# A change to a kernel

A Trainium2 kernel in raw Bass. Each change is traced through the code before it is run; then its result is given, and at the end why.

## The inputs

From the reference program:

~~~python
kernel_name = 'mk_seq_preln_d1_jaxref_r8_412ad1'
_drawn_inputs = setup_inputs
def setup_inputs(seed: int=0):
    np.random.seed(seed)
    _w = jnp.asarray
    def _L0_attn_setup():
        import jax, jax.numpy as jnp
        import numpy as np
        HIDDEN = 256
        N_HEADS = 16
        HEAD_DIM = HIDDEN // N_HEADS
        def rotate_half(x):
            x1, x2 = jnp.split(x, 2, axis=-1)
            return jnp.concatenate([-x2, x1], axis=-1)
        key = jax.random.key(seed)
        k0, k1, k2, k3, k4 = jax.random.split(key, 5)
        B, S = (1, 256)
        scale = 1.0 / np.sqrt(HIDDEN)
        return {'hidden_states': jax.random.normal(k0, (B, S, HIDDEN), dtype=jnp.float32), 'Wq': jax.random.normal(k1, (HIDDEN, HIDDEN), dtype=jnp.float32) * scale, 'Wk': jax.random.normal(k2, (HIDDEN, HIDDEN), dtype=jnp.float32) * scale, 'Wv': jax.random.normal(k3, (HIDDEN, HIDDEN), dtype=jnp.float32) * scale, 'Wo': jax.random.normal(k4, (HIDDEN, HIDDEN), dtype=jnp.float32) * scale, 'gate': jnp.zeros((1, N_HEADS, 1, 1), dtype=jnp.float32)}
    _L0_attn_in = _L0_attn_setup()
    def _L0_ffn_setup():
        import jax, jax.numpy as jnp
        import numpy as np
        B, S, H, F, E, K = (2, 128, 256, 688, 8, 2)
        key = jax.random.key(seed)
        k0, k1, k2, k3, k4 = jax.random.split(key, 5)
        x = jax.random.normal(k0, (B, S, H), dtype=jnp.float32)
        router_w = jax.random.normal(k1, (E, H), dtype=jnp.float32) * 0.02
        gate_w = jax.random.normal(k2, (E, F, H), dtype=jnp.float32) * 0.02
        up_w = jax.random.normal(k3, (E, F, H), dtype=jnp.float32) * 0.02
        down_w = jax.random.normal(k4, (E, H, F), dtype=jnp.float32) * 0.02
        return {'x': x, 'router_w': router_w, 'gate_w': gate_w, 'up_w': up_w, 'down_w': down_w}
    _L0_ffn_in = _L0_ffn_setup()
    _d = {'L0_attn_hidden_states': _L0_attn_in['hidden_states'], 'L0_attn_Wq': _L0_attn_in['Wq'], 'L0_attn_Wk': _L0_attn_in['Wk'], 'L0_attn_Wv': _L0_attn_in['Wv'], 'L0_attn_Wo': _L0_attn_in['Wo'], 'L0_attn_gate': _L0_attn_in['gate'], 'L0_ffn_router_w': _L0_ffn_in['router_w'], 'L0_ffn_gate_w': _L0_ffn_in['gate_w'], 'L0_ffn_up_w': _L0_ffn_in['up_w'], 'L0_ffn_down_w': _L0_ffn_in['down_w']}
    _x0 = _d['L0_attn_hidden_states']
    _d['L0_attn_hidden_states'] = jax.random.normal(jax.random.fold_in(jax.random.key(seed), 1), (1, 1024, 256), dtype=_x0.dtype)
    del _x0
    return _d
def setup_inputs(seed=0):
    import zlib
    import numpy as np
    out = dict(_drawn_inputs(seed))
    spreads = {'L0_attn_gate': (0.0, 0.8)}
    factors = {'L0_ffn_router_w': 3.276,
     'L0_ffn_gate_w': 2.879,
     'L0_ffn_up_w': 2.855,
     'L0_ffn_down_w': 2.86}
    for name, (base, spread) in spreads.items():
        noise = np.random.default_rng([zlib.crc32(name.encode()), seed]).standard_normal(out[name].shape)
        drawn = base * np.exp(spread * noise) if base else spread * noise
        out[name] = jnp.asarray(drawn.astype(out[name].dtype))
    for name, factor in factors.items():
        out[name] = (out[name] * factor).astype(out[name].dtype)
    return out
~~~

## The kernel

This version passes the check below. Parts that the changes do not touch are left out, as marked.

~~~python
import math
from contextlib import ExitStack
import concourse.bass as bass
from concourse import mybir
from concourse.alu_op_type import AluOpType as ALU
import numpy as np
ACT = mybir.ActivationFunctionType
F32, BF16, U32, I32 = mybir.dt.float32, mybir.dt.bfloat16, mybir.dt.uint32, mybir.dt.int32
AX = mybir.AxisListType
P = 128
T, H, NH = 1024, 256, 16
HD = H // NH
TT, HB = T // P, H // P
HALF = T // 2
E, F, K = 8, 688, 2
FB = [P, P, P, P, 88, 88]
FO = [sum(FB[:i]) for i in range(len(FB))]
FN = F // 2
UR = 32
PER = P // UR
CAP = 2 * P + UR
TILES = [("A", e) for e in range(E)] + [("M", m) for m in range(E // PER)] + [("B", e) for e in range(E)]
MORE = (T - CAP + P - 1) // P
NMORE = 16
NSLOT = (E * T) + P
ROW = H + 3
EPS = 1e-5
NQ = NH // 4
UNITS = 2 * NQ
STEPS = 32
GROUPS = 6
QPART = [0, 0, 1, 1, 0, 2]
KPART = [0, 1, 0, 1, 2, 0]
SROWS = GROUPS * HD
LEAD = 44
PEEL = 11
MINUS_ONES = float(np.array(0xBF80BF80, np.uint32).view(np.float32))
C_ID, C_MASK, C_TRI, C_LTI, C_J, C_IOTA = 0, 128, 256, 384, 448, 456
C_COUNT = C_IOTA + E
C_PAD = C_COUNT + NMORE
C_TOK = C_PAD + 1
C_LIST = C_TOK + TT
NCONST = C_LIST + E
# ... lines 44 to 60 left out
def block_kernel(nc, x_d, w_d, rope_d, const_d, gate_d, router_d, gu_d, dn_d, out_d):
    ctx = ExitStack()
    with ctx:
        WORDS = 53200
        mem = ctx.enter_context(nc.sbuf_tensor("mem", [P, WORDS], F32))
        psum = ctx.enter_context(nc.psum_tensor("psum", [P, 8, 512], F32))
# ... lines 67 to 76 left out
        G = 0
# ... lines 78 to 94 left out
        A = E * HB * 2 * F
# ... lines 96 to 103 left out
        def keep(*shape, dt=F32, parts=P):
            n = int(np.prod(shape))
            n = n if dt != BF16 else (n + 1) // 2
            v = words(at[0], *shape, dt=dt, parts=parts)
            at[0] += n
            return v
# ... lines 110 to 155 left out
        slot = keep(2, K, 4, dt=U32)
# ... lines 157 to 170 left out
        more_i = keep(2, dt=I32)
        meta = keep(2, 3)
        off = keep(3)
        weight_y = keep(4)
        token_y = keep(4, K, dt=U32)
        assert at[0] <= WORDS, at[0]
        at[0] = b_v
        xg = keep(2, ROW)
        xgT = keep(2, HB, P)
        act_g = keep(2, F)
        hid = keep(2, F)
        hidT = keep(2, len(FB), P)
        yt = keep(2, H)
        assert at[0] <= b_end, at[0] - b_end
        ident = const[:, C_ID:C_ID + P]
        parts_d = nc.dram_tensor("parts_d", [2, 3, H, T], BF16).ap()
        xg_d = nc.dram_tensor("xg_d", [NSLOT, ROW], F32).ap()
        sum_d = nc.dram_tensor("sum_d", [T + P, H], F32).ap()
        def sem(name):
            return ctx.enter_context(nc.semaphore(name))
# ... lines 191 to 210 left out
        sct_ps, exp_ready, av_ps, osb_ready, v_staged = (sem(n) for n in
            ("sct_ps", "exp_ready", "av_ps", "osb_ready", "v_staged"))
        oT_ps, oT_read = sem("oT_ps"), sem("oT_read")
# ... lines 214 to 217 left out
        slot_ready, more_ready = sem("slot_ready"), sem("more_ready")
        more_in, more_x_ps, more_x, more_gu, more_silu, more_hid, more_h_ps, more_h, more_y, more_yt, more_taken, more_added, more_done = (
            sem(n) for n in ("more_in", "more_x_ps", "more_x", "more_gu", "more_silu", "more_hid", "more_h_ps", "more_h",
                             "more_y", "more_yt", "more_taken", "more_added", "more_done"))
        sum_init, scattered = sem("sum_init"), [sem("scattered0"), sem("scattered1")]
        gu_in, dn_in = sem("gu_in"), sem("dn_in")
        xg_in = [sem("xg_in0"), sem("xg_in1")]
        xgT_ps, xgT_ready, gu_ps, silu_ready, hid_ready = (sem(n) for n in
            ("xgT_ps", "xgT_ready", "gu_ps", "silu_ready", "hid_ready"))
        hidT_ps, hidT_ready, y_ps, y_ready, y_added = (sem(n) for n in
            ("hidT_ps", "hidT_ready", "y_ps", "y_ready", "y_added"))
        out_done = sem("out_done")
        QK_IDX = [(0, 0), (0, 1), (1, 0), (1, 1)]
        x_v = x_d.rearrange("o (n p) h -> p (o n) h", p=P)
        pv = parts_d.rearrange("w s (b p) t -> w s p b t", p=P)
        banks = lambda i, n: psum[:, i:i + n, :].rearrange("p b c -> p (b c)")
        cols = lambda hf: slice(hf * HALF, (hf + 1) * HALF)
        ALL = STEPS * UNITS
        def attention(eng, steps):
            for t in range(PEEL):
                steps(0, t)
            with eng.Fori(0, NQ // 2) as i:
                for t in range(PEEL, 2 * STEPS + PEEL):
                    steps(i, t)
            for t in range(PEEL, NQ * STEPS):
                steps(NQ // 2, t)
        LW = P + 8
        LIN = [list(range(g, min(g + 3, HB * TT))) for g in range(0, HB * TT, 3)]
        LIN_BANK = [4, 5, 6, 7, 6, 7]
        LIN_STEP = [29, 31, 33, 39, 41, 43]
        def bank(hf, idx):
            return (4, 0, 5, 4, 6, 4, 5, 6)[idx] if hf else 7
        TAIL = ALL - LEAD + 4
        LAST = STEPS * (UNITS - 1)
        TURN, RETURN = 9, 15
        def has_seven(n):
            u, r = n // STEPS, n % STEPS
            return n >= PEEL and n < NQ * STEPS + TURN - 2 and (r >= RETURN or r < TURN - 2)
# ... lines 256 to 268 left out
        def last_in_seven(n, t):
            at = n if isinstance(n, int) else t + 2 * STEPS
            return n - next(d for d in range(at) if at - d < TAIL and RING[at - d] == 7)
        POST = {NQ * STEPS + n: w for n, w in {
# ... lines 273 to 279 left out
        SIDE = {NQ * STEPS + n: w for n, w in {
# ... lines 281 to 286 left out
        def shared(t):
            return TILES[t][0] == "M"
        def experts(t):
            kind, e = TILES[t]
            return range(PER * e, PER * e + PER) if kind == "M" else (e,)
        def loads(t):
            return sum(PER if shared(n) else 1 for n in range(t % 2, t + 1, 2))
        def adds(t):
            return sum(K if shared(n) else 1 for n in range(t + 1))
        def meta_slot(t):
            return 2 + t if t < 2 else t % 2
        def place(i, t):
            return 2 * i + t // STEPS, t % STEPS, 2 * STEPS * i + t
        block = ctx.enter_context(nc.Block())
        @block.sync
        def _(sp):
# ... lines 303 to 355 left out
            def start_sum(hf):
                sp.wait_ge(x2_ready, 2 * hf + 2)
                sp.dma_start(sum_d[hf * HALF:(hf + 1) * HALF].rearrange("(n p) h -> p n h", p=P),
                             x[:, 4 * hf:4 * hf + 4]).then_inc(sum_init, 16)
            def load_xg(t):
                kind, e = TILES[t]
                if kind == "M":
                    for j in range(PER):
                        row = (PER * e + j) * T + 2 * P
                        sp.dma_start(xg[UR * j:UR * j + UR, t % 2], xg_d[row:row + UR, :]).then_inc(xg_in[t % 2], 16)
                else:
                    row = e * T + (P if kind == "B" else 0)
                    sp.dma_start(xg[:, t % 2], xg_d[row:row + P, :]).then_inc(xg_in[t % 2], 16)
            start_sum(0)
            sp.dma_start(sum_d[T:], x[:, 0]).then_inc(sum_init, 16)
            sp.wait_ge(v_staged, UNITS)
            sp.wait_ge(scattered[0], 16 * K * 4)
            load_xg(0)
            load_xg(1)
            for t in range(2, len(TILES)):
                if t == 3:
                    start_sum(1)
                if t == E:
                    sp.wait_ge(scattered[1], 16 * K * 4)
                sp.wait_ge(xgT_ready, t - 1)
                load_xg(t)
            sp.wait_ge(more_ready, 2)
            some = sp.value_load(more_i[0:1, 0:1], min_val=0, max_val=1)
            more = sp.value_load(more_i[0:1, 1:2], min_val=0, max_val=NMORE)
            sp.wait_ge(y_added, 16 * adds(len(TILES) - 1))
            with sp.If(some):
                with sp.Fori(0, NMORE) as i:
                    with sp.If_lt(sp.to_reg(i), more):
                        row = sp.value_load(row_i[0:1, bass.ts(i, 1)], min_val=0, max_val=E * T)
                        sp.dma_start(xg[:, 0], xg_d[bass.ds(row, P), :]).then_inc(more_in, 16)
                        sp.wait_ge(more_added, 16 * i + 16)
                        sp.sem_inc(more_done, 1)
            sp.dma_start(out_d.rearrange("o (p n) h -> p (o n h)", p=P),
                         sum_d[0:T].rearrange("(p n) h -> p (n h)", p=P)).then_inc(out_done, 16)
            sp.wait_ge(out_done, 16)
        @block.gpsimd
        def _(pool):
            pool.memset(e_base, math.e)
# ... lines 399 to 404 left out
            def reciprocal_root(c, n):
                pool.wait_ge(var_ready, n)
                nc.gpsimd.tensor_tensor(rstd[:, c], rstd[:, c], half_c[:, c], ALU.pow).then_inc(rstd_ready, 1)
# ... lines 408 to 451 left out
            def scatter(hf):
                pool.wait_ge(slot_ready, hf + 1)
                for n in range(4):
                    for k in range(K):
                        pool.indirect_dma_start(
                            out=xg_d, out_offset=bass.IndirectOffsetOnAxis(ap=slot[:, hf, k, n:n + 1], axis=0),
                            in_=xn2[:, n, k], in_offset=None).then_inc(scattered[hf], 16)
            def second_exp(hf):
                pool.wait_ge(top_ready, hf + 1)
                nc.gpsimd.tensor_tensor(pw_e, e_base, pw_d, ALU.pow).then_inc(pexp_ready, 1)
# ... lines 462 to 469 left out
            def load_down(chunks):
                for c in chunks:
                    pool.dma_start(dn[0:FB[c], c], dn_d[FO[c]:FO[c] + FB[c]]).then_inc(dn_in, 16)
            def add_y(t):
                if t:
                    pool.wait_ge(y_added, 16 * adds(t - 1))
                pool.wait_ge(y_ready, t + 1)
                for k in range(K if shared(t) else 1):
                    if k:
                        pool.wait_ge(y_added, 16 * adds(t) - 16)
                    pool.indirect_dma_start(
                        out=sum_d, out_offset=bass.IndirectOffsetOnAxis(ap=token_y[:, meta_slot(t), k:k + 1], axis=0),
                        in_=yt[:, t % 2], in_offset=None, compute_op=ALU.add).then_inc(y_added, 16)
            pool.wait_ge(sct_ps, LAST)
            load_down((0, 1, 2, 4))
            pool.wait_ge(sct_ps, ALL)
            load_down((3, 5))
            reciprocal_root(slice(4, 8), 6)
            second_exp(1)
            pool.wait_ge(lg_ps, 2)
            pool.dma_start(gu[:, E - 1], gu_d[:, E - 1]).then_inc(gu_in, 16)
            scatter(1)
            pool.wait_ge(sum_init, 48)
            for t in range(len(TILES)):
                add_y(t)
            pool.wait_ge(more_ready, 2)
            some = pool.value_load(more_i[0:1, 0:1], min_val=0, max_val=1)
            more = pool.value_load(more_i[0:1, 1:2], min_val=0, max_val=NMORE)
            with pool.If(some):
                with pool.Fori(0, NMORE) as i:
                    with pool.If_lt(pool.to_reg(i), more):
                        pool.wait_ge(more_yt, i + 1)
                        pool.sem_inc(more_taken, 1)
                        pool.indirect_dma_start(
                            out=sum_d, out_offset=bass.IndirectOffsetOnAxis(ap=token_y[:, 0, 0:1], axis=0),
                            in_=yt[:, 0], in_offset=None, compute_op=ALU.add).then_inc(more_added, 16)
        @block.scalar
        def _(act):
            act.dma_start(wqkv[:, 0], w_d[:, 0]).then_inc(w_in[0], 16)
            act.dma_start(gate, gate_d.to_broadcast([P, NH])).then_inc(gate_in, 16)
            act.wait_ge(x_in[3], 16)
            act.dma_start(rope, rope_d).then_inc(rope_in, 16)
# ... lines 512 to 543 left out
            def turned_copy(hf, n):
                if n < 2:
                    act.wait_ge(combT_ps, 2 * hf + n + 1)
                    nc.scalar.copy(combT[:, n], psum[:, bank(hf, n)]).then_inc(combT_ready, 1)
                else:
                    act.wait_ge(xn2T_ps, 2 * hf + n - 1)
                    nc.scalar.copy(xn2T[:, n - 2], psum[:, bank(hf, n + 2)]).then_inc(xn2T_ready, 1)
# ... lines 551 to 568 left out
            turned_copy(1, 1)
            def silu(par):
                return nc.scalar.activation(act_g[:, par].rearrange("p (b c) -> p b c", b=2), psum[:, 0:2, 0:FN], ACT.Silu)
            def weigh(par, slot):
                return nc.scalar.activation(yt[:, par], psum[:, 6, 0:H], ACT.Copy,
                                            scale=weight_y[:, slot:slot + 1])
            for t in range(len(TILES) + 1):
                if t < len(TILES):
                    act.wait_ge(gu_ps, t + 1)
                    silu(t % 2).then_inc(silu_ready, 1)
                if t == 0:
                    turned_copy(1, 2)
                    turned_copy(1, 3)
                else:
                    if t > 2:
                        act.wait_ge(y_added, 16 * adds(t - 3))
                    act.wait_ge(y_ps, t)
                    weigh((t - 1) % 2, meta_slot(t - 1)).then_inc(y_ready, 1)
            act.wait_ge(more_ready, 2)
            some = act.value_load(more_i[0:1, 0:1], min_val=0, max_val=1)
            more = act.value_load(more_i[0:1, 1:2], min_val=0, max_val=NMORE)
            with act.If(some):
                with act.Fori(0, NMORE) as i:
                    with act.If_lt(act.to_reg(i), more):
                        act.wait_ge(more_gu, i + 1)
                        silu(0).then_inc(more_silu, 1)
                        act.wait_ge(more_y, i + 1)
                        weigh(0, 0).then_inc(more_yt, 1)
        @block.vector
        def _(dve):
            V = nc.vector
            chain = [0]
            def link(ins):
                chain[0] += 1
                ins.then_inc(dve_step, 1)
                dve.wait_ge(dve_step, chain[0])
            def spreads(lo, hi):
                for n in range(lo, hi):
                    ins = V.bn_aggr(mv[:, n], stat[:, n])
                link(ins)
                V.tensor_scalar(rstd[:, lo:hi], mv[:, lo:hi, 1], EPS, None, ALU.add).then_inc(var_ready, 1)
# ... lines 610 to 706 left out
            def mix(u, qd, hf):
                o = psum[:, 7].rearrange("p (b j c) -> p b j c", b=4, j=4)
                dve.wait_ge(oT_ps, u + 1)
                V.reciprocal(den_r, o[:, :, :, HD]).then_inc(oT_read, 1)
                dve.wait_ge(oT_read, 4 * u + 1)
                om = omg.rearrange("p (q j) -> p q j", q=NQ)[:, qd]
                V.tensor_tensor(den_g, den_r, om.unsqueeze(1).to_broadcast([P, 4, 4]), ALU.mult).then_inc(oT_read, 1)
                dve.wait_ge(oT_read, 4 * u + 2)
                dst = comb.rearrange("p n (q c) -> p q n c", q=NQ)[:, qd]
                V.tensor_tensor(dst.rearrange("p n (j c) -> p n j c", c=HD), o[:, :, :, 0:HD],
                                den_g.unsqueeze(3).to_broadcast([P, 4, 4, HD]), ALU.mult).then_inc(oT_read, 1)
                dve.wait_ge(oT_read, 4 * u + 3)
                src = lin[:, 4 * hf:4 * hf + 4].rearrange("p n (q c) -> p q n c", q=NQ)[:, qd]
                V.tensor_tensor(dst, dst, src, ALU.add).then_inc(oT_read, 1)
            def add_x(hf, n):
                dve.wait_ge(wo_ps, 2 * hf + n + 1)
                c = slice(4 * hf + 2 * n, 4 * hf + 2 * n + 2)
                V.tensor_tensor(x[:, c], x[:, c], psum[:, bank(hf, 2 + n)].rearrange("p (n c) -> p n c", n=2),
                                ALU.add).then_inc(x2_ready, 1)
            def second_stats(hf, n, last=False):
                dve.wait_ge(x2_ready, 2 * hf + n // 2 + 1)
                ins = V.bn_stats(stat[:, 4 * hf + n], x[:, 4 * hf + n])
                if last:
                    link(ins)
            def second_norm(hf, k, n):
                if k == n == 0:
                    dve.wait_ge(rstd_ready, 5 + hf)
                    if hf:
                        dve.wait_ge(scattered[0], 16 * K * 4)
                    else:
                        dve.wait_ge(xg_filled, 16 * (E + 1))
                m = 4 * hf + n
                V.tensor_scalar(xn2[:, n, k, 0:H], x[:, m], mv[:, m, 0:1], rstd[:, m:m + 1],
                                ALU.subtract, ALU.mult).then_inc(xn2_ready, 1)
            def best(hf):
                dve.wait_ge(lg_ps, hf + 1)
                V.tensor_copy(lg, psum[:, bank(hf, 6), 0:4 * E].rearrange("p (n e) -> p n e", e=E)).then_inc(lg_read, 1)
                dve.wait_ge(lg_read, hf + 1)
                for n in range(4):
                    ins = V.max(top[:, n], lg[:, n])
                link(ins)
                V.tensor_tensor(pw_d, top[:, :, 1], top[:, :, 0], ALU.subtract).then_inc(top_ready, 1)
            def best_index():
                for n in range(4):
                    ins = V.max_index(topi[:, n], top[:, n], lg[:, n])
                link(ins)
            def choose(hf):
                link(V.tensor_copy(topf, topi[:, :, 0:K]))
                iota = const[:, C_IOTA:C_IOTA + E].unsqueeze(1).to_broadcast([P, 4, E])
                for k in range(K):
                    ins = V.tensor_tensor(onehot[:, k], topf[:, :, k:k + 1].to_broadcast([P, 4, E]), iota, ALU.is_equal)
                link(ins)
                V.tensor_tensor(chosen[:, 4 * hf:4 * hf + 4], onehot[:, 0], onehot[:, 1], ALU.add).then_inc(chosen_ready, 1)
            def row_weights(hf):
                dve.wait_ge(pexp_ready, hf + 1)
                link(V.tensor_scalar(pw_s, pw_e, 1.0, None, ALU.add))
                link(V.reciprocal(xn2[:, :, 0, H], pw_s))
                V.tensor_tensor(xn2[:, :, 1, H], xn2[:, :, 0, H], pw_e, ALU.mult)
                for k in range(K):
                    V.tensor_copy(xn2[:, :, k, H + 1], const[:, C_TOK + 4 * hf:C_TOK + 4 * hf + 4])
                    V.memset(xn2[:, :, k, H + 2], float(k))
# ... lines 768 to 776 left out
            def slots(hf):
                link(V.tensor_reduce(slot_f, sel, AX.X, ALU.add))
                V.tensor_copy(slot[:, hf], slot_f).then_inc(slot_ready, 1)
# ... lines 780 to 782 left out
            def steps(i, t):
# ... lines 784 to 786 left out
                if r == TURN + 1 and t > TURN + 1:
                    unit = u - 1
                    mix(unit, (u + 3) % NQ, 0 if not isinstance(n, int) or unit < NQ else 1)
                if isinstance(n, int) and n in SIDE:
                    f, k = SIDE[n]
                    if f == "add":
                        add_x(0, k)
# ... lines 794 to 811 left out
            def turned_x(par):
                return V.tensor_copy(xgT[:, par], psum[:, 7, 0:HB * P].rearrange("p (b c) -> p b c", b=HB))
            def xgT_copy(t):
                dve.wait_ge(xgT_ps, t + 1)
                V.tensor_copy(meta[:, t % 2], xg[:, t % 2, H:ROW])
                turned_x(t % 2).then_inc(xgT_ready, 1)
            def times(par):
                return V.tensor_tensor(hid[:, par].rearrange("p (b c) -> p b c", b=2),
                                       act_g[:, par].rearrange("p (b c) -> p b c", b=2), psum[:, 2:4, 0:FN], ALU.mult)
            def hidden(t):
                dve.wait_ge(silu_ready, t + 1)
                times(t % 2).then_inc(hid_ready, 1)
            def turned_hidden(par):
                V.tensor_copy(hidT[:, par, 0:4], psum[:, 4].rearrange("p (c t) -> p c t", c=4))
                return V.tensor_copy(hidT[0:FB[4], par, 4:6], psum[0:FB[4], 5, 0:2 * P].rearrange("p (c t) -> p c t", c=2))
            def hidT_copy(t):
                dve.wait_ge(hidT_ps, t + 1)
                turned_hidden(t % 2).then_inc(hidT_ready, 1)
            def take_meta(t):
                if t >= 4:
                    dve.wait_ge(y_added, 16 * adds(t - 2))
                dve.wait_ge(xgT_ready, t + 1)
                slot, m = meta_slot(t), meta[:, t % 2]
                V.tensor_copy(weight_y[:, slot:slot + 1], m[:, 0:1])
                if shared(t):
                    pad = const[:, C_PAD:C_PAD + 1]
                    link(V.tensor_tensor(off[:, K:], m[:, 1:2], pad, ALU.subtract))
                    for k in range(K):
                        ins = V.scalar_tensor_tensor(out=off[:, k:k + 1], in0=m[:, 2:3], scalar=float(k), in1=off[:, K:],
                                                     op0=ALU.is_equal, op1=ALU.mult)
                    link(ins)
                    V.tensor_tensor(token_y[:, slot], off[:, 0:K], pad.to_broadcast([P, K]), ALU.add)
                else:
                    V.tensor_copy(token_y[:, slot, 0:1], m[:, 1:2])
            attention(dve, steps)
            mix(UNITS - 1, NQ - 1, 1)
            xgT_copy(0)
            for k in range(2):
                add_x(1, k)
                for n in (2 * k, 2 * k + 1):
                    second_stats(1, n, last=n == 3)
            spreads(4, 8)
            take_meta(0)
            xgT_copy(1)
            take_meta(1)
            for n in range(4):
                second_norm(1, 0, n)
            hidden(0)
            for n in range(4):
                second_norm(1, 1, n)
            best(1)
            best_index()
            choose(1)
            row_weights(1)
            positions(1)
            slots(1)
            hidT_copy(0)
            hidden(1)
            xgT_copy(2)
            take_meta(2)
            link(V.tensor_tensor(rows, low, cnt, ALU.add))
            link(V.tensor_tensor(cmp_j, rows.unsqueeze(2).to_broadcast([P, E, MORE]),
                                 const[:, C_J:C_J + MORE].unsqueeze(1).to_broadcast([P, E, MORE]), ALU.is_gt))
            link(V.tensor_reduce(tiles, cmp_j, AX.X, ALU.add))
# ... lines 876 to 886 left out
            link(V.tensor_reduce(ex_n, tau_n, AX.X, ALU.add))
            V.tensor_scalar(ex_i, ex_f, float(E - 1), None, ALU.min).then_inc(more_ready, 1)
            link(V.tensor_tensor(ex_r, ex_n, count, ALU.add))
            link(V.tensor_scalar(ex_n, ex_r, float(P), float(CAP), ALU.mult, ALU.add))
            V.tensor_scalar(row_i, ex_n, float(E * T), None, ALU.min).then_inc(more_ready, 1)
            hidT_copy(1)
            xgT_copy(3)
            hidden(2)
            hidT_copy(2)
            for t in range(3, len(TILES)):
                take_meta(t)
                if t + 1 < len(TILES):
                    xgT_copy(t + 1)
                hidden(t)
                hidT_copy(t)
# ... lines 902 to 904 left out
            with dve.If(some):
                with dve.Fori(0, NMORE) as i:
                    with dve.If_lt(dve.to_reg(i), more):
                        dve.wait_ge(more_x_ps, i + 1)
                        V.tensor_copy(weight_y[:, 0:1], xg[:, 0, H:H + 1])
                        V.tensor_copy(token_y[:, 0, 0:1], xg[:, 0, H + 1:H + 2])
                        turned_x(0).then_inc(more_x, 1)
                        dve.wait_ge(more_silu, i + 1)
                        times(0).then_inc(more_hid, 1)
# ... lines 914 to 916 left out
        def _(pe):
            def mm(*a, **k):
                return nc.tensor.matmul(*a, **k)
# ... lines 920 to 1011 left out
                ins.then_inc(av_ps, 1)
            def turn_o(u, par, scores=None):
                pe.wait_ge(osb_ready, u + 1)
                if scores is not None:
                    pe.wait_ge(exp_ready, scores)
                if isinstance(u, int) and u == NQ:
                    pe.wait_ge(x2_ready, 2)
                if isinstance(u, int) and u == NQ + 1:
                    pe.wait_ge(slot_ready, 1)
                for b in range(4):
                    ins = nc.tensor.transpose(psum[:, 7, b * P:(b + 1) * P], osb[:, par, b * P:(b + 1) * P], ident)
                ins.then_inc(oT_ps, 1)
            def project(hf, k, blocks):
                for n in range(2):
                    for b in blocks:
                        ins = mm(psum[:, bank(hf, 2 + k), n * H:(n + 1) * H],
                                 combT[:, b, (2 * k + n) * P:(2 * k + n + 1) * P], wo[:, b],
                                 start=(n == b == 0), stop=(b == HB - 1), skip_group_check=True)
                return ins
            def post(hf, f, k):
                if f == "combT":
                    if hf:
                        pe.wait_ge(oT_read, 4 * (NQ + 2 * k + 2))
                        pe.wait_ge(exp_ready, TAIL)
                    else:
                        pe.wait_ge(oT_read, 4 * NQ)
                        if k:
                            pe.wait_ge(combT_ready, 1)
                    for n in range(4):
                        ins = nc.tensor.transpose(psum[:, bank(hf, k), n * P:(n + 1) * P],
                                                  comb[:, n, k * P:(k + 1) * P], ident)
                    ins.then_inc(combT_ps, 1)
                if f == "wo":
                    blocks = range(HB) if not hf else (0,)
                    pe.wait_ge(combT_ready, 2 * hf + len(blocks))
                    pe.wait_ge(wo_in, 16)
                    if k and not hf:
                        pe.wait_ge(x2_ready, 1)
                    ins = project(hf, k, blocks)
                    if not hf:
                        ins.then_inc(wo_ps, 1)
                if f == "xn2T":
                    b = k - 2
                    pe.wait_ge(xn2_ready, 8 * hf + 4)
                    if not hf:
                        pe.wait_ge(xn2T_ready, 1) if b else pe.wait_ge(oT_read, 4 * (NQ + 1))
                    for n in range(4):
                        ins = nc.tensor.transpose(psum[:, bank(hf, 4 + b), n * P:(n + 1) * P],
                                                  xn2[:, n, 0, b * P:(b + 1) * P], ident)
                    ins.then_inc(xn2T_ps, 1)
                if f == "logits":
                    pe.wait_ge(xn2T_ready, 2 * hf + 2)
                    pe.wait_ge(router_in, 16)
                    for n in range(4):
                        for b in range(HB):
                            ins = mm(psum[:, bank(hf, 6), n * E:(n + 1) * E], xn2T[:, b, n * P:(n + 1) * P],
                                     router[:, b], start=(b == 0), stop=(b == HB - 1))
                    ins.then_inc(lg_ps, 1)
                if f == "rank":
                    pe.wait_ge(chosen_ready, hf + 1)
                    o = psum[:, bank(hf, 7), 0:4 * E]
                    c = chosen[:, 4 * hf:4 * hf + 4].rearrange("p n e -> p (n e)")
                    mm(o, tri_b, c, start=True, stop=False)
                    for n in range(3):
                        ins = mm(o[:, (n + 1) * E:].rearrange("p (n e) -> p n e", e=E), ones_b,
                                 chosen[:, 4 * hf + n:4 * hf + n + 1].to_broadcast([P, 3 - n, E]), start=False,
                                 stop=(n == 2))
                    o = psum[:, bank(hf, 7), 4 * E:5 * E]
                    for n in range(4):
                        ins = mm(o, ones_b, chosen[:, 4 * hf + n], start=(n == 0), stop=(n == 3))
                    ins.then_inc(rank_ps, 1)
# ... lines 1083 to 1106 left out
                    turn_o(u - 1, (t // STEPS - 1) % 2, last_in_seven(n, t) + 1)
                if isinstance(n, int) and n in POST:
                    post(*POST[n])
            def columns(par, es, chunks):
                for c in chunks:
                    for b in range(HB):
                        for j, e in enumerate(es):
                            r = slice(0, P) if len(es) == 1 else slice(UR * j, UR * j + UR)
                            ins = mm(psum[r, c, 0:FN], xgT[:, par, b, r], gu[:, e, b, c * FN:(c + 1) * FN],
                                     start=(b == 0), stop=(b == HB - 1), skip_group_check=len(es) > 1)
                return ins
            def gate_up(t, chunks=range(4)):
                if 0 in chunks:
                    pe.wait_ge(xgT_ready, t + 1)
                    pe.wait_ge(gu_in, 16 * (E if t >= E - 1 else E - 1))
                if t and 2 in chunks:
                    pe.wait_ge(hid_ready, t)
                elif t:
                    pe.wait_ge(silu_ready, t)
                ins = columns(t % 2, experts(t), chunks)
                if 3 in chunks:
                    ins.then_inc(gu_ps, 1)
            def turned(par):
                for b in range(HB):
                    ins = nc.tensor.transpose(psum[:, 7, b * P:(b + 1) * P], xg[:, par, b * P:(b + 1) * P], ident)
                return ins
            def turn_x(t):
                pe.wait_ge(xg_in[t % 2], 16 * loads(t))
                if t:
                    pe.wait_ge(xgT_ready, t)
                turned(t % 2).then_inc(xgT_ps, 1)
# ... lines 1138 to 1142 left out
            def turn_hidden(t):
                pe.wait_ge(hid_ready, t + 1)
                if t:
                    pe.wait_ge(hidT_ready, t)
                hidden_turned(t % 2).then_inc(hidT_ps, 1)
            def products(par, es):
                for c, n in enumerate(FB):
                    for j, e in enumerate(es):
                        r = slice(0, P) if len(es) == 1 else slice(UR * j, UR * j + UR)
                        ins = mm(psum[r, 6, 0:H], hidT[0:n, par, c, r], dn[0:n, c, e], start=(c == 0),
                                 stop=(c == len(FB) - 1), skip_group_check=len(es) > 1)
                return ins
            def down(t):
                pe.wait_ge(hidT_ready, t + 1)
                if t:
                    pe.wait_ge(y_ready, t)
                products(t % 2, experts(t)).then_inc(y_ps, 1)
            attention(pe, steps)
            product(NQ // 2, NQ * STEPS // 4 - 1)
            pe.wait_ge(oT_read, 4 * (UNITS - 1))
            turn_o(UNITS - 1, 1)
            post(1, "combT", 1)
            turn_x(0)
            pe.wait_ge(combT_ready, 4)
            for k in range(2):
                project(1, k, (1,)).then_inc(wo_ps, 1)
            turn_x(1)
            gate_up(0)
            post(1, "xn2T", 2)
            post(1, "xn2T", 3)
            gate_up(1, (0, 1))
            post(1, "logits", 0)
            gate_up(1, (2, 3))
            post(1, "rank", 0)
            turn_x(2)
            turn_hidden(0)
            pe.wait_ge(dn_in, 16 * len(FB))
            down(0)
            turn_hidden(1)
            for t in range(2, len(TILES)):
                gate_up(t)
                if t + 1 < len(TILES):
                    turn_x(t + 1)
                down(t - 1)
                turn_hidden(t)
            down(len(TILES) - 1)
            pe.wait_ge(more_ready, 2)
            some = pe.value_load(more_i[0:1, 0:1], min_val=0, max_val=1)
            more = pe.value_load(more_i[0:1, 1:2], min_val=0, max_val=NMORE)
# ... lines 1192 to 1203 left out
def kernel(**inputs):
# ... lines 1205 to 1209 left out
    gate_up = np.concatenate([f["ffn_gate_w"], f["ffn_up_w"]], 1)
# ... lines 1211 to 1223 left out
    args = [nc.dram_tensor(n, a.shape, mybir.dt.from_np(a.dtype), kind="ExternalInput").ap()
            for n, a in arrays.items()]
    args.append(nc.dram_tensor("out", [1, T, H], F32, kind="ExternalOutput").ap())
# ... lines 1227 to 1229 left out
~~~

## The check

Each version is built for the chip and then run in the instruction-level simulator with its race detector on. The run must end, and the outputs must be finite and agree with the reference within bounds. A version can fail by a data race, a semaphore race, a deadlock, NaN or inf, wrong values, a read of memory that it has not written, or a refusal by the build. The simulator fills memory that was never written with NaN and refuses most reads of bytes that still belong to an earlier tile. The race detector takes semaphore waits and drains, with what follows from them, as order. Queue order serves between TensorE's matmuls and transposes, except in the row-tile case below; on another engine it does not order a compute instruction's write after an earlier compute instruction's read, whatever the distance. It also counts as data races, when nothing orders them, two engines on one PSUM bank and 32-partition quadrant, reads included; two matmuls from different row tiles of one tiling mode into one bank and quadrant; and two Pool instructions in which different Q7 cores both read or both write the same 16 partitions, the cores being counted from each operand's start partition. A wait on an engine's compute instruction covers its earlier compute instructions. Most reads of SBUF or PSUM bytes last written under another tensor's name are refused, padding included.

## Change 1, to the kernel above

~~~diff
--- before.py
+++ after.py
@@ -19,7 +19,11 @@
 UR = 32
 PER = P // UR
 CAP = 2 * P + UR
-TILES = [("A", e) for e in range(E)] + [("M", m) for m in range(E // PER)] + [("B", e) for e in range(E)]
+ENDS = 2
+TILES = ([("A", e) for e in range(E - ENDS)] + [("M", m) for m in range(E // PER)] + [("B", e) for e in range(E)]
+         + [("A", e) for e in range(E - ENDS, E)])
+NT = len(TILES)
+DIRECT = NT - ENDS
 MORE = (T - CAP + P - 1) // P
 NMORE = 16
 NSLOT = (E * T) + P
@@ -171,8 +175,8 @@
         more_i = keep(2, dt=I32)
         meta = keep(2, 3)
         off = keep(3)
-        weight_y = keep(4)
-        token_y = keep(4, K, dt=U32)
+        weight_y = keep(NT + 1)
+        token_y = keep(NT + 1, K, dt=U32)
         assert at[0] <= WORDS, at[0]
         at[0] = b_v
         xg = keep(2, ROW)
@@ -180,7 +184,7 @@
         act_g = keep(2, F)
         hid = keep(2, F)
         hidT = keep(2, len(FB), P)
-        yt = keep(2, H)
+        yt = keep(3, H)
         assert at[0] <= b_end, at[0] - b_end
         ident = const[:, C_ID:C_ID + P]
         parts_d = nc.dram_tensor("parts_d", [2, 3, H, T], BF16).ap()
@@ -219,6 +223,7 @@
         more_in, more_x_ps, more_x, more_gu, more_silu, more_hid, more_h_ps, more_h, more_y, more_yt, more_taken, more_added, more_done = (
             sem(n) for n in ("more_in", "more_x_ps", "more_x", "more_gu", "more_silu", "more_hid", "more_h_ps", "more_h",
                              "more_y", "more_yt", "more_taken", "more_added", "more_done"))
+        more_again = sem("more_again")
         sum_init, scattered = sem("sum_init"), [sem("scattered0"), sem("scattered1")]
         gu_in, dn_in = sem("gu_in"), sem("dn_in")
         xg_in = [sem("xg_in0"), sem("xg_in1")]
@@ -228,6 +233,7 @@
             ("hidT_ps", "hidT_ready", "y_ps", "y_ready", "y_added"))
         out_done = sem("out_done")
         QK_IDX = [(0, 0), (0, 1), (1, 0), (1, 1)]
+        out_v = out_d.rearrange("o n h -> (o n) h")
         x_v = x_d.rearrange("o (n p) h -> p (o n) h", p=P)
         pv = parts_d.rearrange("w s (b p) t -> w s p b t", p=P)
         banks = lambda i, n: psum[:, i:i + n, :].rearrange("p b c -> p (b c)")
@@ -246,9 +252,10 @@
         LIN_BANK = [4, 5, 6, 7, 6, 7]
         LIN_STEP = [29, 31, 33, 39, 41, 43]
         def bank(hf, idx):
-            return (4, 0, 5, 4, 6, 4, 5, 6)[idx] if hf else 7
+            return (4, 6, 5, 4, 6, 7, 6, 6)[idx] if hf else 7
         TAIL = ALL - LEAD + 4
         LAST = STEPS * (UNITS - 1)
+        FIRST_X = ALL - 14
         TURN, RETURN = 9, 15
         def has_seven(n):
             u, r = n // STEPS, n % STEPS
@@ -293,8 +300,8 @@
             return sum(PER if shared(n) else 1 for n in range(t % 2, t + 1, 2))
         def adds(t):
             return sum(K if shared(n) else 1 for n in range(t + 1))
-        def meta_slot(t):
-            return 2 + t if t < 2 else t % 2
+        def needs(t):
+            return E if any(E - 1 in experts(n) for n in range(t + 1)) else E - 1
         def place(i, t):
             return 2 * i + t // STEPS, t % STEPS, 2 * STEPS * i + t
         block = ctx.enter_context(nc.Block())
@@ -372,27 +379,33 @@
             sp.wait_ge(scattered[0], 16 * K * 4)
             load_xg(0)
             load_xg(1)
-            for t in range(2, len(TILES)):
+            for t in range(2, NT):
                 if t == 3:
                     start_sum(1)
-                if t == E:
+                if t == E - ENDS:
                     sp.wait_ge(scattered[1], 16 * K * 4)
                 sp.wait_ge(xgT_ready, t - 1)
                 load_xg(t)
+            def copy_out():
+                sp.dma_start(out_v.rearrange("(p n) h -> p (n h)", p=P),
+                             sum_d[0:T].rearrange("(p n) h -> p (n h)", p=P)).then_inc(out_done, 16)
+            sp.wait_ge(y_added, 16 * adds(DIRECT - 1))
+            copy_out()
             sp.wait_ge(more_ready, 2)
             some = sp.value_load(more_i[0:1, 0:1], min_val=0, max_val=1)
             more = sp.value_load(more_i[0:1, 1:2], min_val=0, max_val=NMORE)
-            sp.wait_ge(y_added, 16 * adds(len(TILES) - 1))
+            sp.wait_ge(out_done, 16)
+            sp.wait_ge(y_added, 16 * adds(NT - 1))
             with sp.If(some):
+                sp.wait_ge(more_again, 16 * ENDS)
                 with sp.Fori(0, NMORE) as i:
                     with sp.If_lt(sp.to_reg(i), more):
                         row = sp.value_load(row_i[0:1, bass.ts(i, 1)], min_val=0, max_val=E * T)
                         sp.dma_start(xg[:, 0], xg_d[bass.ds(row, P), :]).then_inc(more_in, 16)
                         sp.wait_ge(more_added, 16 * i + 16)
                         sp.sem_inc(more_done, 1)
-            sp.dma_start(out_d.rearrange("o (p n) h -> p (o n h)", p=P),
-                         sum_d[0:T].rearrange("(p n) h -> p (n h)", p=P)).then_inc(out_done, 16)
-            sp.wait_ge(out_done, 16)
+                copy_out()
+                sp.wait_ge(out_done, 32)
         @block.gpsimd
         def _(pool):
             pool.memset(e_base, math.e)
@@ -470,16 +483,20 @@
             def load_down(chunks):
                 for c in chunks:
                     pool.dma_start(dn[0:FB[c], c], dn_d[FO[c]:FO[c] + FB[c]]).then_inc(dn_in, 16)
+            def add_rows(t, k, to, done):
+                pool.indirect_dma_start(
+                    out=to, out_offset=bass.IndirectOffsetOnAxis(ap=token_y[:, t, k:k + 1], axis=0),
+                    in_=yt[:, t % 3], in_offset=None, compute_op=ALU.add).then_inc(done, 16)
             def add_y(t):
                 if t:
                     pool.wait_ge(y_added, 16 * adds(t - 1))
+                if t == DIRECT:
+                    pool.wait_ge(out_done, 16)
                 pool.wait_ge(y_ready, t + 1)
                 for k in range(K if shared(t) else 1):
                     if k:
                         pool.wait_ge(y_added, 16 * adds(t) - 16)
-                    pool.indirect_dma_start(
-                        out=sum_d, out_offset=bass.IndirectOffsetOnAxis(ap=token_y[:, meta_slot(t), k:k + 1], axis=0),
-                        in_=yt[:, t % 2], in_offset=None, compute_op=ALU.add).then_inc(y_added, 16)
+                    add_rows(t, k, sum_d if t < DIRECT else out_v, y_added)
             pool.wait_ge(sct_ps, LAST)
             load_down((0, 1, 2, 4))
             pool.wait_ge(sct_ps, ALL)
@@ -490,19 +507,22 @@
             pool.dma_start(gu[:, E - 1], gu_d[:, E - 1]).then_inc(gu_in, 16)
             scatter(1)
             pool.wait_ge(sum_init, 48)
-            for t in range(len(TILES)):
+            for t in range(NT):
                 add_y(t)
             pool.wait_ge(more_ready, 2)
             some = pool.value_load(more_i[0:1, 0:1], min_val=0, max_val=1)
             more = pool.value_load(more_i[0:1, 1:2], min_val=0, max_val=NMORE)
             with pool.If(some):
+                pool.wait_ge(y_added, 16 * adds(NT - 1))
+                for t in range(DIRECT, NT):
+                    if t > DIRECT:
+                        pool.wait_ge(more_again, 16 * (t - DIRECT))
+                    add_rows(t, 0, sum_d, more_again)
                 with pool.Fori(0, NMORE) as i:
                     with pool.If_lt(pool.to_reg(i), more):
                         pool.wait_ge(more_yt, i + 1)
                         pool.sem_inc(more_taken, 1)
-                        pool.indirect_dma_start(
-                            out=sum_d, out_offset=bass.IndirectOffsetOnAxis(ap=token_y[:, 0, 0:1], axis=0),
-                            in_=yt[:, 0], in_offset=None, compute_op=ALU.add).then_inc(more_added, 16)
+                        add_rows(NT, 0, sum_d, more_added)
         @block.scalar
         def _(act):
             act.dma_start(wqkv[:, 0], w_d[:, 0]).then_inc(w_in[0], 16)
@@ -569,21 +589,27 @@
             turned_copy(1, 1)
             def silu(par):
                 return nc.scalar.activation(act_g[:, par].rearrange("p (b c) -> p b c", b=2), psum[:, 0:2, 0:FN], ACT.Silu)
-            def weigh(par, slot):
-                return nc.scalar.activation(yt[:, par], psum[:, 6, 0:H], ACT.Copy,
-                                            scale=weight_y[:, slot:slot + 1])
-            for t in range(len(TILES) + 1):
-                if t < len(TILES):
-                    act.wait_ge(gu_ps, t + 1)
-                    silu(t % 2).then_inc(silu_ready, 1)
-                if t == 0:
-                    turned_copy(1, 2)
-                    turned_copy(1, 3)
-                else:
-                    if t > 2:
-                        act.wait_ge(y_added, 16 * adds(t - 3))
-                    act.wait_ge(y_ps, t)
-                    weigh((t - 1) % 2, meta_slot(t - 1)).then_inc(y_ready, 1)
+            def weigh(t):
+                return nc.scalar.activation(yt[:, t % 3], psum[:, 6, 0:H], ACT.Copy, scale=weight_y[:, t:t + 1])
+            def tile_silu(t):
+                act.wait_ge(gu_ps, t + 1)
+                silu(t % 2).then_inc(silu_ready, 1)
+            def tile_weigh(t):
+                if t > 2:
+                    act.wait_ge(y_added, 16 * adds(t - 3))
+                act.wait_ge(y_ps, t + 1)
+                weigh(t).then_inc(y_ready, 1)
+            tile_silu(0)
+            tile_silu(1)
+            turned_copy(1, 2)
+            turned_copy(1, 3)
+            tile_silu(2)
+            tile_weigh(0)
+            tile_weigh(1)
+            for t in range(3, NT):
+                tile_silu(t)
+                tile_weigh(t - 1)
+            tile_weigh(NT - 1)
             act.wait_ge(more_ready, 2)
             some = act.value_load(more_i[0:1, 0:1], min_val=0, max_val=1)
             more = act.value_load(more_i[0:1, 1:2], min_val=0, max_val=NMORE)
@@ -593,7 +619,7 @@
                         act.wait_ge(more_gu, i + 1)
                         silu(0).then_inc(more_silu, 1)
                         act.wait_ge(more_y, i + 1)
-                        weigh(0, 0).then_inc(more_yt, 1)
+                        weigh(NT).then_inc(more_yt, 1)
         @block.vector
         def _(dve):
             V = nc.vector
@@ -787,6 +813,9 @@
                 if r == TURN + 1 and t > TURN + 1:
                     unit = u - 1
                     mix(unit, (u + 3) % NQ, 0 if not isinstance(n, int) or unit < NQ else 1)
+                if isinstance(n, int) and n == FIRST_X + 1:
+                    xgT_copy(0)
+                    take_meta(0)
                 if isinstance(n, int) and n in SIDE:
                     f, k = SIDE[n]
                     if f == "add":
@@ -828,11 +857,9 @@
                 dve.wait_ge(hidT_ps, t + 1)
                 turned_hidden(t % 2).then_inc(hidT_ready, 1)
             def take_meta(t):
-                if t >= 4:
-                    dve.wait_ge(y_added, 16 * adds(t - 2))
                 dve.wait_ge(xgT_ready, t + 1)
-                slot, m = meta_slot(t), meta[:, t % 2]
-                V.tensor_copy(weight_y[:, slot:slot + 1], m[:, 0:1])
+                m = meta[:, t % 2]
+                V.tensor_copy(weight_y[:, t:t + 1], m[:, 0:1])
                 if shared(t):
                     pad = const[:, C_PAD:C_PAD + 1]
                     link(V.tensor_tensor(off[:, K:], m[:, 1:2], pad, ALU.subtract))
@@ -840,34 +867,38 @@
                         ins = V.scalar_tensor_tensor(out=off[:, k:k + 1], in0=m[:, 2:3], scalar=float(k), in1=off[:, K:],
                                                      op0=ALU.is_equal, op1=ALU.mult)
                     link(ins)
-                    V.tensor_tensor(token_y[:, slot], off[:, 0:K], pad.to_broadcast([P, K]), ALU.add)
+                    V.tensor_tensor(token_y[:, t], off[:, 0:K], pad.to_broadcast([P, K]), ALU.add)
+                elif t >= DIRECT:
+                    link(V.tensor_scalar(off[:, 0:1], m[:, 1:2], float(T), -float(HALF), ALU.is_ge, ALU.mult))
+                    V.tensor_tensor(token_y[:, t, 0:1], off[:, 0:1], m[:, 1:2], ALU.add)
                 else:
-                    V.tensor_copy(token_y[:, slot, 0:1], m[:, 1:2])
+                    V.tensor_copy(token_y[:, t, 0:1], m[:, 1:2])
             attention(dve, steps)
             mix(UNITS - 1, NQ - 1, 1)
-            xgT_copy(0)
+            xgT_copy(1)
+            take_meta(1)
             for k in range(2):
                 add_x(1, k)
                 for n in (2 * k, 2 * k + 1):
                     second_stats(1, n, last=n == 3)
             spreads(4, 8)
-            take_meta(0)
-            xgT_copy(1)
-            take_meta(1)
-            for n in range(4):
-                second_norm(1, 0, n)
+            xgT_copy(2)
             hidden(0)
-            for n in range(4):
-                second_norm(1, 1, n)
+            for k in range(K):
+                for n in range(4):
+                    second_norm(1, k, n)
+            hidT_copy(0)
+            hidden(1)
             best(1)
             best_index()
             choose(1)
             row_weights(1)
             positions(1)
             slots(1)
-            hidT_copy(0)
-            hidden(1)
-            xgT_copy(2)
+            xgT_copy(3)
+            hidT_copy(1)
+            hidden(2)
+            hidT_copy(2)
             take_meta(2)
             link(V.tensor_tensor(rows, low, cnt, ALU.add))
             link(V.tensor_tensor(cmp_j, rows.unsqueeze(2).to_broadcast([P, E, MORE]),
@@ -889,13 +920,9 @@
             link(V.tensor_tensor(ex_r, ex_n, count, ALU.add))
             link(V.tensor_scalar(ex_n, ex_r, float(P), float(CAP), ALU.mult, ALU.add))
             V.tensor_scalar(row_i, ex_n, float(E * T), None, ALU.min).then_inc(more_ready, 1)
-            hidT_copy(1)
-            xgT_copy(3)
-            hidden(2)
-            hidT_copy(2)
-            for t in range(3, len(TILES)):
+            for t in range(3, NT):
                 take_meta(t)
-                if t + 1 < len(TILES):
+                if t + 1 < NT:
                     xgT_copy(t + 1)
                 hidden(t)
                 hidT_copy(t)
@@ -906,8 +933,8 @@
                 with dve.Fori(0, NMORE) as i:
                     with dve.If_lt(dve.to_reg(i), more):
                         dve.wait_ge(more_x_ps, i + 1)
-                        V.tensor_copy(weight_y[:, 0:1], xg[:, 0, H:H + 1])
-                        V.tensor_copy(token_y[:, 0, 0:1], xg[:, 0, H + 1:H + 2])
+                        V.tensor_copy(weight_y[:, NT:], xg[:, 0, H:H + 1])
+                        V.tensor_copy(token_y[:, NT, 0:1], xg[:, 0, H + 1:H + 2])
                         turned_x(0).then_inc(more_x, 1)
                         dve.wait_ge(more_silu, i + 1)
                         times(0).then_inc(more_hid, 1)
@@ -1012,6 +1039,8 @@
                 ins.then_inc(av_ps, 1)
             def turn_o(u, par, scores=None):
                 pe.wait_ge(osb_ready, u + 1)
+                if isinstance(u, int) and u == UNITS - 1:
+                    pe.wait_ge(xgT_ready, 1)
                 if scores is not None:
                     pe.wait_ge(exp_ready, scores)
                 if isinstance(u, int) and u == NQ:
@@ -1107,6 +1136,9 @@
                     turn_o(u - 1, (t // STEPS - 1) % 2, last_in_seven(n, t) + 1)
                 if isinstance(n, int) and n in POST:
                     post(*POST[n])
+                if isinstance(n, int) and n == FIRST_X:
+                    pe.wait_ge(oT_read, 4 * (UNITS - 1))
+                    turn_x(0)
             def columns(par, es, chunks):
                 for c in chunks:
                     for b in range(HB):
@@ -1118,7 +1150,7 @@
             def gate_up(t, chunks=range(4)):
                 if 0 in chunks:
                     pe.wait_ge(xgT_ready, t + 1)
-                    pe.wait_ge(gu_in, 16 * (E if t >= E - 1 else E - 1))
+                    pe.wait_ge(gu_in, 16 * needs(t))
                 if t and 2 in chunks:
                     pe.wait_ge(hid_ready, t)
                 elif t:
@@ -1158,34 +1190,42 @@
                     pe.wait_ge(y_ready, t)
                 products(t % 2, experts(t)).then_inc(y_ps, 1)
             attention(pe, steps)
+            pe.wait_ge(exp_ready, ALL - 3)
+            gate_up(0, (0,))
             product(NQ // 2, NQ * STEPS // 4 - 1)
-            pe.wait_ge(oT_read, 4 * (UNITS - 1))
+            gate_up(0, (1,))
             turn_o(UNITS - 1, 1)
+            gate_up(0, (2, 3))
             post(1, "combT", 1)
-            turn_x(0)
+            turn_x(1)
             pe.wait_ge(combT_ready, 4)
             for k in range(2):
                 project(1, k, (1,)).then_inc(wo_ps, 1)
-            turn_x(1)
-            gate_up(0)
+            gate_up(1, (0, 1))
+            turn_x(2)
+            gate_up(1, (2, 3))
             post(1, "xn2T", 2)
+            pe.wait_ge(xgT_ready, 3)
             post(1, "xn2T", 3)
-            gate_up(1, (0, 1))
+            turn_hidden(0)
+            gate_up(2, (0, 1))
             post(1, "logits", 0)
-            gate_up(1, (2, 3))
+            gate_up(2, (2, 3))
             post(1, "rank", 0)
-            turn_x(2)
-            turn_hidden(0)
+            turn_x(3)
+            turn_hidden(1)
             pe.wait_ge(dn_in, 16 * len(FB))
+            pe.wait_ge(slot_ready, 2)
             down(0)
-            turn_hidden(1)
-            for t in range(2, len(TILES)):
+            turn_hidden(2)
+            down(1)
+            for t in range(3, NT):
                 gate_up(t)
-                if t + 1 < len(TILES):
+                if t + 1 < NT:
                     turn_x(t + 1)
                 down(t - 1)
                 turn_hidden(t)
-            down(len(TILES) - 1)
+            down(NT - 1)
             pe.wait_ge(more_ready, 2)
             some = pe.value_load(more_i[0:1, 0:1], min_val=0, max_val=1)
             more = pe.value_load(more_i[0:1, 1:2], min_val=0, max_val=NMORE)
~~~

### Trace

1. Hunks in order.
- TILES: A0-5, M0-1, B0-7, A6-7; NT=18, ENDS=2, DIRECT=16.
- weight_y and token_y get NT+1=19 slots, indexed by tile; yt gets 3 buffers.
- New semaphore more_again; new view out_v.
- bank(1,·) becomes (4,6,5,4,6,7,6,6); new FIRST_X; needs() replaces meta_slot.
- SP: the scattered[1] wait moves to t=6; the copy to out comes before tiles 16 and 17, and again under `some`.
- Pool: add_rows targets sum_d or out_v; tiles 16 and 17 are repeated into sum_d under `some`.
- ACT: silu runs two tiles ahead at the start; weigh(t) uses yt[t%3].
- DVE: xgT_copy(0) and take_meta(0) move into attention; the y_added wait in take_meta goes; direct tiles adjust their pad index; the order at the start changes, take_meta(2) included.
- PE: turn_x(0) moves into attention; gate_up, turn_hidden and down are reordered at the start; new waits on xgT_ready and slot_ready.

2. Can the three yt buffers be overwritten early? weigh(3) writes yt[0] after `act.wait_ge(y_added, 16 * adds(0))` = 16, which is tile 0's add. weigh(8) writes yt[2] after adds(5)=6, so 96. weigh(17) waits for adds(14): 6 A + 2·2 M + 7 B = 17, so 272. M tiles issue K=2 adds and count both. Closed.

3. Does out receive both the copy and the direct adds? SP waits y_added 16·adds(15)=288, then copies sum_d to out. Pool at t=16 waits 288 and out_done 16 before adding to out_v. The indirect adds are serialised by y_added. The Trainium skill's DMA page says duplicate indices in one accumulating scatter lose addends, so pad rows matter: a direct tile maps a token at or above T to token minus 512. The printed A loads for t<6 wait only on scattered[0], which is consistent with A rows holding only tokens below 512; pads then land from 512 up, apart from real ones. The layout sits in `second_base` and `fill`, left out. Nothing printed contradicts it.

4. Does the `some` path hold? Pool waits y_added 16·adds(17)=320, adds tile 16, waits more_again 16, adds tile 17. yt[16%3=1] and yt[17%3=2] are still intact, and the extra tiles use yt[18%3=0]. SP has passed out_done 16, so its read of sum_d is over before it waits more_again 32. Pool's add of tile 16 into sum_d follows y_added 320, which follows the out_done wait before tile 16's first add. Closed.

5. Do the PSUM banks clash at the half-1 start? combT 1 goes to bank 6, and `pe.wait_ge(combT_ready, 4)` precedes xn2T 2 there. xn2T 3 goes to bank 7 after xgT_ready 3, which covers tile 2's transpose. Logits in bank 6 wait xn2T_ready 4; rank waits chosen_ready 2, after the lg read. down(0) in bank 6 waits slot_ready 2, after the rank read. turn_x(3) in bank 7 follows the xn2T_ready 4 wait. turn_hidden(0) uses banks 4 and 5 after hid_ready 1, and hidden(0) follows the add_x reads. The early gate_up(0) in banks 0 and 1 rests partly on score_bank, left out.

6. Is there a cycle at the start? hidden(0) needs silu_ready 1, so gate_up(0), which needs xgT_ready 1. tile_silu(1) needs gate_up(1,(2,3)), so hid_ready 1, and hidden(0) stands before second_norm. The PE's turn_x(2) needs xgT_ready 2 and the load of tile 2 (xgT_ready 1). xn2T needs xn2_ready 12, after hidden(0). gate_up(2,(2,3)) needs hid_ready 2; DVE reaches hidden(1) after hidT_copy(0), fed by turn_hidden(0), already issued. hidT_copy(2) needs turn_hidden(2) after down(0), which needs slot_ready 2, before it on DVE. No cycle.

7. Are meta and reused tiles safe on DVE? xgT_copy(2) writes meta[0] after take_meta(0), with the link of spreads between. xgT_copy(3) writes meta[1] after later links cover take_meta(1). xgT_copy(5) waits xgT_ps 6; PE's gate_up(4) before it waited xgT_ready 5, after take_meta(3). hidT[0] is rewritten by hidT_copy(2) after hidT_ps 3, behind down(0). Closed.

8. Who writes weight_y[:,t] and token_y[:,t] before they are read? The reader chain is weigh(t) ← y_ps t+1 ← down(t) ← hidT_ready t+1 ← hidT_copy(t). It orders take_meta(t) only if that stands before hidT_copy(t) on DVE. For t=0 and t=1 it does. In the loop `take_meta(t)` precedes `hidT_copy(t)`, at t=3, t=9 and t=17 alike. For t=2 the new order is `xgT_copy(3)`, `hidT_copy(1)`, `hidden(2)`, `hidT_copy(2)`, `take_meta(2)`. Before the change take_meta(2) stood ahead of hidT_copy(2).

9. Does another wait close tile 2? down(2) runs in PE's t=3 trip. Before it:
- gate_up(3) waits xgT_ready 4 (xgT_copy(3)), gu_in, and hid_ready 3 (hidden(2)).
- turn_x(4) waits xg_in[0] 48 and xgT_ready 4; SP's load_xg(4) waits only xgT_ready 3.
- down(2) itself waits hidT_ready 3 and y_ready 2.

Every DVE increment in that list precedes take_meta(2). The next ones, more_ready, xgT_ready 5 and hid_ready 4, are waited only later: turn_hidden(3) follows down(2). On ACT, tile_silu(3) waits gu_ps 4, and tile_weigh(2) has t=2, so no y_added wait, only y_ps 3. hidden_turned is left out, but its call for tile 2 belongs before down(2) and no printed DVE increment past take_meta(2) is due there.

10. Consequence: ACT's `scale=weight_y[:, t:t + 1]` at t=2 reads a column that DVE's `V.tensor_copy(weight_y[:, t:t + 1], m[:, 0:1])` writes, with no semaphore path between. Pool's add for tile 2 waits y_added 32 and y_ready 3, both from the same chain, so its read of token_y[:,2,0:1] is unordered as well. The old two-slot reuse is gone, so the column was never written earlier. In time the two small copies, after one wait already met, should finish long before down(2)'s six matmuls, so values would probably be right. The order is still missing.

11. Remaining: the sum for the keep() region grows by 45 words and the b_v region by 256; the totals cannot be formed. Operands of the new tensor_scalar are SBUF and legal for DVE; the link orders its result before the following add.

12. Weighing: the start has no visible cycle, and banks and output adds are ordered. The missing edge from take_meta(2) to weigh(2) and to Pool's tile-2 offsets is there on every schedule. The forecast is a reported data race on weight_y or token_y; a read of unwritten bytes would need an unlikely delay.

Verdict before the run: it fails with a data race (chance of passing: 8 in 100).

### Result

The version failed with a data race.

~~~text
RaceCondition: Single-core race (core 0)
READ(mem) without proper synchronization with prior op WRITE(mem) which is DVE instruction #385, but this READ is only synchronized with DVE instructions through #384.
Prior Instruction I-2298 : DVE TensorCopy wait:S[xgT_ready]>=3 out=[dt.float32@mem_set+52415:[[53200, 128], [1, 1]]] in=[dt.float32@mem_set+52404:[[53200, 128], [1, 1]]] 
Current Instruction I-1418 : ACT Activation wait:S[y_ps]>=3 out=[dt.float32@mem_set+46278:[[53200, 128], [1, 256]]] in=[dt.float32@psum_set+3072:[[4096, 128], [1, 256]], 0, dt.float32@mem_set+52415:[[53200, 128], [1, 1]], 0] func=ActivationFunctionType.Copy  update:S[y_ready]++1
~~~

## Trying a fix

Step 8 found this fault. DVE #385 copies `meta` word 52404 into word 52415: `meta` and `off` take 9 words, so `weight_y` starts at 52413 and 52415 is column 2. ACT's wait `y_ps` >= 3 reaches only #384. `take_meta(2)` must precede `hidT_copy(2)`.

~~~diff
--- before.py
+++ after.py
@@ -899,6 +899,6 @@
             hidT_copy(1)
             hidden(2)
+            take_meta(2)
             hidT_copy(2)
-            take_meta(2)
             link(V.tensor_tensor(rows, low, cnt, ALU.add))
             link(V.tensor_tensor(cmp_j, rows.unsqueeze(2).to_broadcast([P, E, MORE]),
~~~

`hidT_ready` 3 then follows both copies of `take_meta(2)`, and down(2), `y_ps` 3 and `y_ready` 3 carry that order to ACT and Pool. Its own wait, `xgT_ready` 3, is met by the earlier `xgT_copy(2)`, so no cycle, count or space changes. Tiles 3 to 17 already have this order. The remaining risk is a later fault hidden by this stop, in the direct adds, the pad indices or the left-out extra-tile lines. Chance of passing: 85 in 100.

The patched version passed the check.

The pass confirms that the order of two DVE calls was the fault, and nothing that it hid fails in this check; the patched version was not run on a chip. The patch cures the fault and adds no wait. No other printed place needs the same mend: `take_meta(0)`, `take_meta(1)` and the loop's calls already stand ahead of their `hidT_copy`.

## Why change 1 failed

The rule comes from the check: a wait on an engine's compute instruction covers its earlier compute instructions, so a copy issued after the increment is not covered. In the kernel before change 1, `take_meta(2)` stood right after `xgT_copy(2)`, ahead of `hidT_copy(2)`, and was covered.

The Trainium skill's architecture page calls unsynced concurrent access to the same memory a real hazard, so a chip could scale by stale bytes or scatter to a stale row. The margin of six matmuls makes that unlikely in time; not run.

The trace in hindsight. The forecast was right. Step 8 decided it, step 9 ruled out another wait that would close the gap, and step 10 named the pair that the message prints.

Step 3 rested on the row layout in `second_base` and `fill`, step 5 partly on `score_bank`, and step 9 passed over `hidden_turned`, all left out. The timing in step 10 is an estimate. The patched version differs from the failing one only by the move and passes, so for that run it settles the doubts of steps 3, 5 and 11 about pad rows, banks and space, in this check only. The Pool read named in step 10 lacked the same order by the printed code; the message does not name it.

To carry over. When an instruction without its own increment, or an increment that covers it, is moved in an engine's program, check that the instruction still precedes an increment that its readers on other engines wait on, directly or through a chain of waits, above all in hand-ordered first trips that differ from the loop.
